# A change to a kernel

A Trainium2 kernel in raw Bass. Each change is traced through the code before it is run; then its result is given, and at the end why.

## The inputs

The reference program's inputs, by name, type and shape:

~~~text
x: float32 [128, 64, 256]
cond_256: float32 [128, 64]
L0_cond_weight: float32 [256]
L0_cond_bias: float32 [256]
L0_cond_lin_w: float32 [256, 64]
L0_cond_lin_b: float32 [256]
L1_cond_attn_gamma_w: float32 [256, 64]
L1_cond_attn_beta_w: float32 [256, 64]
L1_cond_W_q: float32 [256, 256]
L1_cond_W_k: float32 [256, 256]
L1_cond_W_v: float32 [256, 256]
L1_cond_W_o: float32 [256, 256]
L1_cond_attn_alpha_w: float32 [256, 64]
L1_cond_ffn_gamma_w: float32 [256, 64]
L1_cond_ffn_beta_w: float32 [256, 64]
L1_cond_gate_w: float32 [1024, 256]
L1_cond_hidden_w: float32 [1024, 256]
L1_cond_out_w: float32 [256, 1024]
L1_cond_out_b: float32 [256]
L1_cond_ffn_alpha_w: float32 [256, 64]
~~~

## The kernel

This version passes the check below. Parts that the changes do not touch are left out, as marked.

~~~python
from contextlib import ExitStack
import concourse.bass as bass
from concourse import mybir
ALU = mybir.AluOpType
ACT = mybir.ActivationFunctionType
F32 = mybir.dt.float32
F32R = mybir.dt.float32r
AX_X = mybir.AxisListType.X
P = 128
BATCH, SEQ, D = 128, 64, 256
HEADS, DH, HID, COND = 16, 16, 1024, 64
TOKENS = BATCH * SEQ
KT = D // P
HT = HID // P
BLK = 512
TILES = BLK // P
NBLK = TOKENS // BLK
PART = BLK // 2
PSEQ = PART // SEQ
NPART = 2 * NBLK
HALF = P // 2
NC = 4
VW = 2 * DH
SCALE = (HEADS / D) ** 0.5
ROOT_D = D ** -0.5
LN_EPS, RMS_EPS = 1e-5, 1e-6
SHIFT, A_GAMMA, A_BETA, A_ALPHA, F_GAMMA, F_BETA, F_ALPHA = range(7)
WQ, WK, WV, WO = range(4)
LN_W, LN_B, LIN_B, OUT_B = range(4)
RES = 5
FFN_AT = 12
FIRST_SLOT = -8
FFN_STEPS = 4 * NPART
LAST_SLOT = FFN_AT + FFN_STEPS + 2
SPLITS = {-4: (0, 2), -3: (4,), -2: (6,), 1: (5,), 3: (7,), 6: (8,), 9: (1,), 11: (3,), 12: (9,), 13: (10,), 14: (11,)}
SPLIT_ORDER = [c for chunks in SPLITS.values() for c in chunks]
OUT_W_AT = -3
QUAD = 32
def conditioned_block(nc, x, cond_t, mod_w, feat_vecs, attn_w, gate_w, hidden_w, out_w, identity, head_mask, out_t):
    with ExitStack() as ctx:
        def sb(name, shape, dt=F32):
            return ctx.enter_context(nc.sbuf_tensor(name, shape, dt))
        def sem(name):
            return ctx.enter_context(nc.semaphore(name))
        psum = ctx.enter_context(nc.psum_tensor("psum", [P, 8, BLK], F32))
        bank = [psum[:, i] for i in range(8)]
        gate_bank, hidden_bank, y_bank = bank[0], bank[1], bank[2]
        norm_bank, work = bank[1], bank[7]
        turn_bank = [work, gate_bank]
        score_bank = bank[3:7]
        scores = [psum[:, 3:7, 2 * i * P:(2 * i + 1) * P].rearrange("p r (a k) -> p r a k", k=SEQ) for i in range(2)]
        attended_t = psum[:, 3:7, P:2 * P].rearrange("p s (h t) -> p h s t", h=2)
        mod = sb("mod", [P, 7, KT, BATCH])
        vecs = sb("vecs", [P, 4, KT])
        w_sq = sb("w_sq", [P, KT])
        ident = sb("ident", [P, P])
        warm = sb("warm", [P, 2])
        minus_half = sb("minus_half", [P, TILES])
# ... lines 59 to 77 left out
        xn_hi = sb("xn_hi", [P, KT, PART], F32R)
        xn_lo = sb("xn_lo", [P, KT, PART], F32R)
        q_heads = sb("q_heads", [P, 2, KT, PSEQ, SEQ])
        w_raw = sb("w_raw", [P, 4 * KT * D])
        k_heads = sb("k_heads", [P, 2, KT, PSEQ, 2 * SEQ])
        v_diag = sb("v_diag", [P, 2, PSEQ, 2 * NC, VW])
        least = [sb(f"least{i}", [P, 8]) for i in range(2)]
        row_sum = [sb(f"row_sum{i}", [P, 8]) for i in range(2)]
        inv_sum = [sb(f"inv_sum{i}", [P, 8]) for i in range(2)]
        probs = [sb(f"probs{i}", [P, 8 * SEQ]) for i in range(2)]
        probsT = [sb(f"probsT{i}", [P, NC * P]) for i in range(2)]
        att_hi = sb("att_hi", [P, 2, PART], F32R)
        att_lo = sb("att_lo", [P, 2, PART], F32R)
        gated_a = sb("gated_a", [P, KT, PART])
        squares_f = sb("squares_f", [P, KT, PART])
        square_sum_f = sb("square_sum_f", [P, PART])
        normed_f = sb("normed_f", [P, KT, PART])
        xf_hi = [sb(f"xf_hi{i}", [P, KT, PART], F32R) for i in range(2)]
        xf_lo = [sb(f"xf_lo{i}", [P, KT, PART], F32R) for i in range(2)]
# ... lines 97 to 103 left out
        mod_stage = k_heads[0:COND].rearrange("p a b c d -> p (a b c d)")
        cond_sb = probs[0]
        loaded, mod_loaded, attn_loaded = sem("loaded"), sem("mod_loaded"), sem("attn_loaded")
        half_loaded, rest_loaded = sem("half_loaded"), sem("rest_loaded")
# ... lines 108 to 115 left out
        x_normed, x_turned, res_made = sem("x_normed"), sem("x_turned"), sem("res_made")
# ... lines 117 to 119 left out
        gamma_a, scaled_a, xn_a = sem("gamma_a"), sem("scaled_a"), sem("xn_a")
        hi_a, lo_a = sem("hi_a"), sem("lo_a")
        k_mm, k_out, q_mm, q_out, v_mm, v_out = (sem("k_mm"), sem("k_out"), sem("q_mm"), sem("q_out"),
                                                 sem("v_mm"), sem("v_out"))
        scored, least_made = sem("scored"), sem("least_made")
        scores_read, exp_made = sem("scores_read"), sem("exp_made")
        sum_made, inv_sum_made, probs_made = sem("sum_made"), sem("inv_sum_made"), sem("probs_made")
        probs_turned, probsT_out, attended = sem("probs_turned"), sem("probsT_out"), sem("attended")
        att_hi_made, att_lo_made, wo_mm = sem("att_hi_made"), sem("att_lo_made"), sem("wo_mm")
        gated_a_made, resid_made = sem("gated_a_made"), sem("resid_made")
# ... lines 130 to 135 left out
        block = ctx.enter_context(nc.Block())
        def is_part(m):
            return 0 <= m < NPART
        def is_seq(g):
            return 0 <= g < BATCH
        def is_step(f):
            return 0 <= f < FFN_STEPS
        def wide(g):
            return g < FFN_AT
        def is_group(grp):
            return is_part(grp + 2) or is_part(grp - 2)
        def norm_step(s):
            return 3 if s in (-2, -1) else s % PSEQ
        def split_no(c):
            return SPLIT_ORDER.index(c) + 1
        def norm_cols(grp, n):
            return slice(0 if is_part(grp + 2) else 2 * n, 4 * n if is_part(grp - 2) else 2 * n)
        def part_mod(row, m):
            return mod[:, row, :, m * PSEQ:(m + 1) * PSEQ].unsqueeze(3).broadcast_to([P, KT, PSEQ, SEQ])
        def kt_mod(row, kt, m):
            return mod[:, row, kt, m * PSEQ:(m + 1) * PSEQ].unsqueeze(2).broadcast_to([P, PSEQ, SEQ])
        def by_seq(ap):
            return ap.rearrange("p (s t) -> p s t", t=SEQ)
        def kt_by_seq(ap):
            return ap.rearrange("p k (s t) -> p k s t", t=SEQ)
        def res_part(m):
            return x_res[:, m // 2 % RES, :, m % 2 * PART:(m % 2 + 1) * PART]
        def proj_bank(w, m):
            return y_bank if m == 0 and w in (WQ, WV) else work
        def by_kt(ap):
            return ap.rearrange("p (k c) -> p k c", k=KT)
        def mod_bank(i, width):
            return bank[(0, 2, 3, 4)[i // 4]][:, i % 4 * P:i % 4 * P + width]
        def split_cols(w, i):
            return w[:, i].rearrange("p k d -> p (k d)")
        def raw_weight(i):
            return w_raw[:, i * KT * D:(i + 1) * KT * D]
        def ffn_cols(w, c):
            return w[:].rearrange("p w c -> p (w c)")[:, c * BLK:(c + 1) * BLK]
        def raw_cols(c):
            return ffn_raw[c // 4][:, c % 4 * BLK:(c % 4 + 1) * BLK]
        @block.sync
        def _(sp):
            def load_x(b):
                sp.dma_start(xin[b % 2][:], x[b * BLK:(b + 1) * BLK, :].rearrange("(t p) d -> p t d", p=P)
                             ).then_inc(x_loaded[b % 2], 16)
            def load_half(i):
                sp.dma_start(xin[0][:, 2 * i:2 * i + 2], x[i * PART:(i + 1) * PART, :].rearrange("(t p) d -> p t d", p=P)
                             ).then_inc(half_loaded if i == 0 else x_loaded[0], 16)
            def load_mod(first, last, signal):
                sp.dma_start(mod_stage[:, first * D:last * D].rearrange("p (w d) -> p w d", d=D),
                             mod_w[first:last].rearrange("w c d -> c w d")).then_inc(signal, 16)
            def store(m):
                sp.wait_ge(y_made, m + 1)
                sp.dma_start(out_t.rearrange("(k p) c -> p k c", p=P)[:, :, m * PART:(m + 1) * PART], res_part(m)
                             ).then_inc(stored[m // 2 % RES], 16)
# ... lines 192 to 223 left out
        def _(pe):
            def three_pass(out, stat_hi, stat_lo, mov_hi, mov_lo, first, last):
                pe.matmul(out, stat_hi, mov_hi, start=first, stop=False)
                pe.matmul(out, stat_hi, mov_lo, start=False, stop=False)
                return pe.matmul(out, stat_lo, mov_hi, start=False, stop=last)
            def modulation(first, rows):
                for i in range(first * KT, (first + rows) * KT):
                    row, kt = i // KT, i % KT
                    mm = pe.matmul(mod_bank(i, P), mod_stage[:, row * D + kt * P:row * D + (kt + 1) * P],
                                   cond_sb[0:COND, 0:BATCH], start=True, stop=True)
                mm.then_inc(mod_mm, 1)
            def norm_bank_read(j, grp):
                if j == 0 and is_part(grp + 2):
                    pe.wait_ge(res_made, 2 * (grp + 2) + 2)
                if j == 1 and is_group(grp):
                    pe.wait_ge(ms_read, grp + 3)
                if j == 2 and is_part(grp + 2):
                    pe.wait_ge(scaled_a, grp + 3)
                if j == 2 and is_part(grp - 2):
                    pe.wait_ge(scaled_f, grp - 1)
            def norm_bank_free(s):
                norm_bank_read(norm_step(s - 1), (s - 1) // PSEQ)
                if s - FFN_AT >= 1:
                    pe.wait_ge(prod_made, min(s - FFN_AT, FFN_STEPS))
            def turn_x(m):
                pe.wait_ge(x_normed, m + 1)
                for i in range(2):
                    for kt in range(KT):
                        mm = pe.transpose(norm_bank[:, kt * PART + i * P:kt * PART + (i + 1) * P],
                                          xin[m // 2 % 2][:, m % 2 * 2 + i, kt * P:(kt + 1) * P], ident[:])
                mm.then_inc(x_turned, 1)
            def turn_squares(grp):
                if is_part(grp + 2):
                    pe.wait_ge(sq_sum_a, grp + 3)
                    for i in range(2):
                        mm = pe.transpose(norm_bank[:, i * P:(i + 1) * P], square_sum_a[:, i * P:(i + 1) * P], ident[:])
                if is_part(grp - 2):
                    pe.wait_ge(sq_sum_f, grp - 1)
                    for i in range(2):
                        mm = pe.transpose(norm_bank[:, (2 + i) * P:(3 + i) * P], square_sum_f[:, i * P:(i + 1) * P], ident[:])
                mm.then_inc(ms_mm, 1)
            def spread_inverses(grp):
                pe.wait_ge(inv_made, grp + 3)
                cols = norm_cols(grp, 1)
                for i in range(cols.start, cols.stop):
                    mm = pe.transpose(norm_bank[:, i * P:(i + 1) * P], mean_sq[:, i:i + 1].broadcast_to([P, P]),
                                      ident[:])
                mm.then_inc(inv_spread, 1)
            def project(w, m):
                out = proj_bank(w, m)
                for mt in range(KT):
                    for kt in range(KT):
                        mm = three_pass(out[:, mt * PART:(mt + 1) * PART], w_hi[:, w, kt, mt * P:(mt + 1) * P],
                                        w_lo[:, w, kt, mt * P:(mt + 1) * P], xn_hi[:, kt], xn_lo[:, kt],
                                        kt == 0, kt == KT - 1)
                return mm
            def keys(m):
                if m == 0:
                    pe.wait_ge(w_lo_made, 4)
                pe.wait_ge(lo_a, m + 1)
                if m >= 3:
                    pe.wait_ge(gated_a_made, m - 2)
                elif m == 2:
                    pe.wait_ge(v_out, m)
                elif m == 1:
                    pe.wait_ge(k_out, m)
                project(WK, m).then_inc(k_mm, 1)
            def queries(m):
                if m >= 1:
                    pe.wait_ge(k_out, m + 1)
                project(WQ, m).then_inc(q_mm, 1)
            def values(m):
                pe.wait_ge(q_out, m + 1)
                for t in range(2):
                    tok = slice(t * P, (t + 1) * P)
                    for kt in range(KT):
                        mm = three_pass(proj_bank(WV, m)[:, t * D:(t + 1) * D], xn_hi[:, kt, tok], xn_lo[:, kt, tok],
                                        w_hi[:, WV, kt], w_lo[:, WV, kt], kt == 0, kt == KT - 1)
                mm.then_inc(v_mm, 1)
            def attention_out(m):
                pe.wait_ge(att_lo_made, m + 1)
                pe.wait_ge(v_out, min(m + 3, NPART))
                if m + 3 > NPART:
                    pe.wait_ge(gated_a_made, m)
                for mt in range(KT):
                    for hh in range(2):
                        mm = three_pass(work[:, mt * PART:(mt + 1) * PART], w_hi[:, WO, hh, mt * P:(mt + 1) * P],
                                        w_lo[:, WO, hh, mt * P:(mt + 1) * P], att_hi[:, hh], att_lo[:, hh],
                                        hh == 0, hh == 1)
                mm.then_inc(wo_mm, 1)
            def score_banks_free(s):
                if is_seq(s - 1):
                    pe.wait_ge(scores_read, s)
                if s % PSEQ == 0 and is_part(s // PSEQ - 2):
                    pe.wait_ge(att_lo_made, s // PSEQ - 1)
            def score(g):
# ... lines 320 to 324 left out
                for kt in range(KT):
                    for r in range(4):
                        rows = slice(r * QUAD, (r + 1) * QUAD)
                        mm = pe.matmul(score_bank[r][kt * SEQ:(kt + 1) * SEQ, g % 2 * 2 * P:(g % 2 * 2 + 1) * P], q_heads[rows, m % 2, kt, j],
                                       k_heads[rows, m % 2, kt, j], start=True, stop=True)
                mm.then_inc(scored, 1)
            def turn_bank_free(g):
                grp = (g + 2) // PSEQ
                if g % 2 == 1:
                    if g + 1 - FFN_AT >= 1:
                        pe.wait_ge(act_made, g + 1 - FFN_AT)
                elif g == 0:
                    pe.wait_ge(k_out, 2)
                elif g == 2:
                    pe.wait_ge(v_out, 2)
                elif g % PSEQ == 2:
                    pe.wait_ge(gated_a_made, grp - 1)
                elif is_part(grp + 1):
                    pe.wait_ge(q_out, grp + 2)
                if g >= 2:
                    pe.wait_ge(probsT_out, g - 1)
            def turn_probs(g):
                pe.wait_ge(probs_made, g + 1)
                turn_bank_free(g)
                for r in range(4):
                    mm = pe.transpose(turn_bank[g % 2][:, r * P:(r + 1) * P], probs[g % 2][:, r * P:(r + 1) * P],
                                      ident[:])
                mm.then_inc(probs_turned, 1)
            def turn_copied(s):
                if s % 2 == 0 and is_seq(s - 2):
                    pe.wait_ge(probsT_out, s - 1)
            def times_values(g):
                m, j = g // PSEQ, g % PSEQ
                if j == 0:
                    pe.wait_ge(v_out, m + 1)
                pe.wait_ge(probsT_out, g + 1)
                for hh in range(2):
                    for c in range(NC):
                        at = (2 * hh + c % 2) * P + c // 2 * SEQ
                        mm = pe.matmul(score_bank[j][c * VW:(c + 1) * VW, (2 + hh) * SEQ:(3 + hh) * SEQ],
                                       v_diag[:, m % 2, j, 2 * c + hh], probsT[g % 2][:, at:at + SEQ],
                                       start=True, stop=True)
                mm.then_inc(attended, 1)
            def up(out, which, t, m):
                for kt in range(KT):
                    cols = slice(kt * HID + t * P, kt * HID + (t + 1) * P)
                    mm = three_pass(out, ffn_hi[:, which, cols], ffn_lo[:, which, cols], xf_hi[m % 2][:, kt],
                                    xf_lo[m % 2][:, kt], kt == 0, kt == KT - 1)
                return mm
            def gate(f):
                m, q = f // PSEQ, f % PSEQ
# ... lines 376 to 383 left out
                if f % 2 == 0 and is_seq(f + FFN_AT - 1):
                    pe.wait_ge(probsT_out, f + FFN_AT)
                for u in range(2):
                    mm = up(gate_bank[:, u * PART:(u + 1) * PART], 0, 2 * q + u, m)
                mm.then_inc(gate_mm, 1)
            def hidden(f):
                m, q = f // PSEQ, f % PSEQ
                if f >= 1:
                    pe.wait_ge(prod_made, f)
                norm_bank_read(norm_step(f + FFN_AT), (f + FFN_AT) // PSEQ)
                for u in range(2):
                    mm = up(hidden_bank[:, u * PART:(u + 1) * PART], 1, 2 * q + u, m)
                mm.then_inc(hidden_mm, 1)
            def down(f):
                m, q = f // PSEQ, f % PSEQ
# ... lines 399 to 403 left out
                for mt in range(KT):
                    for u in range(2):
                        cols = slice((2 * q + u) * D + mt * P, (2 * q + u) * D + (mt + 1) * P)
                        tok = slice(u * PART, (u + 1) * PART)
                        out = y_bank[:, mt * PART:(mt + 1) * PART]
                        hi = prod_hi[f % 2][:, tok]
                        pe.matmul(out, ffn_hi[:, 2, cols], hi, start=q == 0 and mt == 0 and u == 0, stop=False)
                        pe.matmul(out, ffn_hi[:, 2, cols], prod_lo[f % 2][:, tok], start=False, stop=False)
                        mm = pe.matmul(out, ffn_lo[:, 2, cols], hi, start=False,
                                       stop=q == 3 and mt == KT - 1 and u == 1)
                mm.then_inc(out_mm, 1)
            pe.wait_ge(mod_loaded, 16 * 2)
            modulation(SHIFT, 2)
            pe.wait_ge(loaded, 16 * 3)
            pe.wait_ge(consts_set, 1)
            for s in range(FIRST_SLOT, LAST_SLOT):
                grp, j, f = s // PSEQ, s % PSEQ, s - FFN_AT
                if s % 2 == 0:
                    for g in (s - 2, s - 1):
                        if is_seq(g):
                            turn_probs(g)
                    score_banks_free(s)
                    for g in (s - 4, s - 3):
                        if is_seq(g):
                            times_values(g)
                    for g in (s, s + 1):
                        if is_seq(g):
                            score(g)
                if s == 0:
                    spread_inverses(-1)
                    values(0)
                    norm_bank_read(2, -1)
                if s % 2 == 0 or s < 0:
                    norm_bank_free(s)
# ... lines 438 to 454 left out
                    queries(grp + 1)
                if s == FIRST_SLOT + 5:
                    turn_squares(grp)
                if j == 2 and 2 <= grp + 1 < NPART:
                    values(grp + 1)
                if s == 1:
                    keys(1)
                if s == 2:
                    queries(1)
                if s == 3:
                    values(1)
                if j == 3 and is_part(grp - 1):
                    attention_out(grp - 1)
                if j == 1 and is_group(grp) and s >= 0:
                    norm_bank_free(s)
                    turn_squares(grp)
                if is_step(f):
                    gate(f)
                    hidden(f)
# ... lines 474 to 476 left out
        def _(dve):
            def token_stats(b, t):
                if t == 0:
                    dve.wait_ge(x_loaded[b % 2], 16 * (b // 2 + 1))
                    if b >= 1:
                        dve.wait_ge(var_made, b + 1)
                op = dve.bn_stats(stats[:, t], xin[b % 2][:, t])
                if t == TILES - 1:
                    op.then_inc(stats_made, 1)
# ... lines 486 to 500 left out
            def half_stats(i):
                dve.wait_ge(half_loaded if i == 0 else x_loaded[0], 16)
                for t in (2 * i, 2 * i + 1):
                    op = dve.bn_stats(stats[:, t], xin[0][:, t])
                op.then_inc(stats_made, 1)
                merge_stats(0, i + 1, slice(2 * i, 2 * i + 2))
            def normalise_half(b, i, no):
                dve.wait_ge(rstd_made, no)
                for t in (2 * i, 2 * i + 1):
                    op = dve.tensor_scalar(xin[b][:, t], xin[b][:, t], mean[b][:, t:t + 1], rstd[b][:, t:t + 1],
                                           ALU.subtract, ALU.mult)
                op.then_inc(x_normed, 1)
# ... lines 513 to 524 left out
                                             op0=ALU.mult, op1=ALU.add).then_inc(res_made, 1)
            def find_least(g):
                dve.wait_ge(scored, g + 2 - g % 2)
                if g >= 2:
                    dve.wait_ge(scores_read, g - 1)
                dve.tensor_reduce(least[g % 2][:].rearrange("p (r a) -> p r a", r=4), scores[g % 2], AX_X, ALU.min
                                  ).then_inc(least_made, 1)
            def centre(g):
                dve.wait_ge(least_made, g + 1)
                if g >= 2:
                    dve.wait_ge(probs_turned, g - 1)
                dve.tensor_tensor(probs[g % 2][:].rearrange("p (r a k) -> p r a k", r=4, k=SEQ), scores[g % 2],
                                  least[g % 2][:].rearrange("p (r a) -> p r a", r=4).unsqueeze(3)
                                  .broadcast_to([P, 4, 2, SEQ]), ALU.subtract).then_inc(scores_read, 1)
            def invert_sums(g):
                if wide(g):
                    dve.wait_ge(exp_made, sum(wide(i) for i in range(g + 1)))
                else:
                    dve.wait_ge(scores_read, g + 1)
                dve.tensor_reduce(row_sum[g % 2][:], probs[g % 2][:].rearrange("p (h k) -> p h k", k=SEQ), AX_X,
                                  ALU.add).then_inc(sum_made, 1)
                dve.wait_ge(sum_made, g + 1)
                if g >= 2:
                    dve.wait_ge(probs_made, g - 1)
                dve.reciprocal(inv_sum[g % 2][:], row_sum[g % 2][:]).then_inc(inv_sum_made, 1)
            def attended_lo(m):
                dve.wait_ge(att_hi_made, m + 1)
                dve.tensor_tensor(kt_by_seq(att_lo[:]), attended_t, kt_by_seq(att_hi[:].bitcast(F32)), ALU.subtract
                                  ).then_inc(att_lo_made, 1)
            def gate_attention(m):
                if m == 0:
                    dve.wait_ge(mod_out, 4)
                dve.wait_ge(wo_mm, m + 1)
                if m >= 1:
                    dve.wait_ge(resid_made, m)
                dve.tensor_tensor(kt_by_seq(gated_a[:]), kt_by_seq(by_kt(work)), part_mod(A_ALPHA, m), ALU.mult
                                  ).then_inc(gated_a_made, 1)
            def mean_squares_out(grp):
# ... lines 563 to 570 left out
            def scale_by_rms(normed, first):
                return dve.tensor_tensor(normed[:], normed[:],
                                         norm_bank[:, first:first + PART].unsqueeze(1).broadcast_to([P, KT, PART]),
                                         ALU.mult)
            def scale_a(m):
                dve.wait_ge(inv_spread, m + 1)
                dve.wait_ge(gamma_a, m + 1)
                scale_by_rms(normed_a, 0).then_inc(scaled_a, 1)
            def scale_f(m):
                dve.wait_ge(inv_spread, m + 5)
                dve.wait_ge(gamma_f, m + 1)
                scale_by_rms(normed_f, PART).then_inc(scaled_f, 1)
            def ffn_split_lo(m):
                dve.wait_ge(hi_f, m + 1)
                dve.tensor_tensor(xf_lo[m % 2][:], normed_f[:], xf_hi[m % 2][:].bitcast(F32), ALU.subtract
                                  ).then_inc(lo_f, 1)
            def activate(f):
                dve.wait_ge(tanh_made, f + 1)
                if f >= 1:
                    dve.wait_ge(prod_made, f)
                dve.scalar_tensor_tensor(out=act_gate, in0=tanh[:], scalar=1.0, in1=gate_bank,
                                         op0=ALU.add, op1=ALU.mult).then_inc(act_made, 1)
            def product(f):
                dve.wait_ge(act_made, f + 1)
                dve.wait_ge(hidden_mm, f + 1)
                if f >= 1:
                    dve.wait_ge(prod_lo_made, f)
                dve.tensor_tensor(prod, hidden_bank, act_gate, ALU.mult).then_inc(prod_made, 1)
            def product_lo(f):
                dve.wait_ge(prod_hi_made, f + 1)
                if f >= 2:
                    dve.wait_ge(out_mm, f - 1)
                dve.tensor_tensor(prod_lo[f % 2][:], prod, prod_hi[f % 2][:].bitcast(F32), ALU.subtract
                                  ).then_inc(prod_lo_made, 1)
            def gate_part(m, mt):
                return dve.scalar_tensor_tensor(out=by_seq(gated_f[:, mt]),
                                                in0=by_seq(y_bank[:, mt * PART:(mt + 1) * PART]),
                                                scalar=vecs[:, OUT_B, mt:mt + 1], in1=kt_mod(F_ALPHA, mt, m),
                                                op0=ALU.add, op1=ALU.mult)
            def gate_ffn(m):
                dve.wait_ge(out_mm, PSEQ * (m + 1))
                if m >= 1:
                    dve.wait_ge(y_made, m)
                for mt in range(KT):
                    op = gate_part(m, mt)
                op.then_inc(gated_f_made, 1)
# ... lines 617 to 624 left out
            def split_ffn_weights(c):
                dve.wait_ge(ffn_hi_made, split_no(c))
                dve.scalar_tensor_tensor(out=ffn_cols(ffn_lo, c), in0=raw_cols(c), scalar=1.0 if c < 8 else 0.5,
                                         in1=ffn_cols(ffn_hi, c).bitcast(F32), op0=ALU.mult, op1=ALU.subtract
                                         ).then_inc(ffn_lo_made, 1)
            def split_attention_weights(w):
                dve.wait_ge(w_hi_made, w + 1)
                dve.tensor_tensor(split_cols(w_lo, w), raw_weight(w), split_cols(w_hi, w).bitcast(F32), ALU.subtract
                                  ).then_inc(w_lo_made, 1)
# ... lines 634 to 648 left out
            for s in range(FIRST_SLOT, LAST_SLOT):
                grp, j, f = s // PSEQ, s % PSEQ, s - FFN_AT
                if j == 1 and 0 <= grp - 4 < NPART - 1:
                    gate_ffn(grp - 4)
# ... lines 653 to 657 left out
                    product_lo(f - 1)
                if s % 2 == 0:
                    for g in (s, s + 1):
                        if is_seq(g):
                            find_least(g)
                            if wide(g):
                                centre(g)
                    if s == 0:
                        scale_a(1)
                    for g in (s, s + 1):
                        if is_seq(g) and wide(g):
                            invert_sums(g)
                if s == FIRST_SLOT + 2:
                    scale_a(0)
                if j == 0 and is_part(grp + 2):
                    make_residual(grp + 2)
                if j == 2 and s >= 0 and is_part(grp + 2):
                    scale_a(grp + 2)
                if j == 2 and is_part(grp - 2):
                    scale_f(grp - 2)
                if is_seq(s) and not wide(s):
                    invert_sums(s)
                if j == 2 and is_part(grp - 1):
                    attended_lo(grp - 1)
                if j == 3 and is_part(grp - 1):
                    gate_attention(grp - 1)
                if s == FIRST_SLOT + 1:
                    normalise_half(0, 1, 2)
                    split_attention_weights(WQ)
                    split_attention_weights(WK)
# ... lines 688 to 709 left out
        def _(act):
            def square_a(m):
                act.wait_ge(res_made, 2 * m + 2)
                if m >= 1:
                    act.wait_ge(sq_sum_a, m)
                act.activation(squares_a[:], res_part(m), ACT.Square, scale=ROOT_D).then_inc(squared_a, 1)
            def square_f(m):
                act.wait_ge(resid_made, m + 1)
                if m >= 1:
                    act.wait_ge(sq_sum_f, m)
                act.activation(squares_f[:], res_part(m), ACT.Square, scale=ROOT_D).then_inc(squared_f, 1)
            def split_hi_a(m):
                act.wait_ge(xn_a, m + 1)
                if m >= 1:
                    act.wait_ge(v_mm, m)
                act.activation(xn_hi[:], normed_a[:], ACT.Copy).then_inc(hi_a, 1)
            def split_hi_f(m):
                act.wait_ge(xn_f, m + 1)
                if m >= 2:
                    act.wait_ge(hidden_mm, PSEQ * (m - 1))
                act.activation(xf_hi[m % 2][:], normed_f[:], ACT.Copy).then_inc(hi_f, 1)
            def keys_out(m):
                act.wait_ge(k_mm, m + 1)
                if m >= 2:
                    act.wait_ge(scored, PSEQ * (m - 1))
                for a in range(2):
                    op = act.activation(k_heads[:, m % 2, :, :, a * SEQ:(a + 1) * SEQ], kt_by_seq(by_kt(work)),
                                        ACT.Copy, scale=pair[:, a:a + 1])
                op.then_inc(k_out, 1)
            def queries_out(m):
                act.wait_ge(q_mm, m + 1)
                if m >= 2:
                    act.wait_ge(scored, PSEQ * (m - 1))
                act.activation(q_heads[:, m % 2].rearrange("p k s t -> p (k s t)"), proj_bank(WQ, m), ACT.Copy, scale=-SCALE
                               ).then_inc(q_out, 1)
            def values_out(m):
                act.wait_ge(v_mm, m + 1)
                if m >= 2:
                    act.wait_ge(attended, PSEQ * (m - 1))
                for s in range(2):
                    for ho in range(2):
                        src = proj_bank(WV, m)[s * HALF:(s + 1) * HALF].rearrange("p (t c w) -> p t c w", t=2, w=VW)
                        dst = v_diag[ho * HALF:(ho + 1) * HALF, m % 2].rearrange("p (t s) c w -> p t s c w", s=2)
                        op = act.activation(dst[:, :, s, :, ho * DH:(ho + 1) * DH],
                                            src[:, :, :, ho * DH:(ho + 1) * DH], ACT.Copy)
                op.then_inc(v_out, 1)
            def score_minima_found(g):
                act.wait_ge(least_made, g + 2)
                if wide(g):
                    act.wait_ge(scores_read, g + 2)
            def exponentials(g):
                if wide(g):
                    act.wait_ge(scores_read, g + 1)
                    act.activation(probs[g % 2][:], probs[g % 2][:], ACT.Exp, scale=-1.0).then_inc(exp_made, 1)
                    return
                score_minima_found(g - g % 2)
                if g % PSEQ == 3 and is_part(g // PSEQ - 1):
                    act.wait_ge(att_lo_made, g // PSEQ)
                if g >= 2:
                    act.wait_ge(probs_turned, g - 1)
                for h in range(8):
                    op = act.activation(probs[g % 2][:, h * SEQ:(h + 1) * SEQ], scores[g % 2][:, h // 2, h % 2], ACT.Exp,
                                        bias=least[g % 2][:, h:h + 1], scale=-1.0)
                op.then_inc(scores_read, 1)
            def probs_out(g):
                act.wait_ge(probs_turned, g + 1)
                if g >= 2:
                    act.wait_ge(attended, g - 1)
                act.activation(probsT[g % 2][:], turn_bank[g % 2], ACT.Copy).then_inc(probsT_out, 1)
            def attended_hi(m):
                g = PSEQ * (m + 1) + 2
                act.wait_ge(attended, PSEQ * (m + 1))
                if is_seq(g):
                    score_minima_found(g)
                if m >= 1:
                    act.wait_ge(wo_mm, m)
                act.activation(kt_by_seq(att_hi[:]), attended_t, ACT.Copy).then_inc(att_hi_made, 1)
            def half_tanh(f):
                act.wait_ge(gate_mm, f + 1)
                if f >= 1:
                    act.wait_ge(act_made, f)
                act.activation(tanh[:], gate_bank, ACT.Tanh, scale=0.5).then_inc(tanh_made, 1)
            def product_hi(f):
                act.wait_ge(prod_made, f + 1)
                if f >= 2:
                    act.wait_ge(out_mm, f - 1)
                act.activation(prod_hi[f % 2][:], prod, ACT.Copy).then_inc(prod_hi_made, 1)
            def split_ffn_weights(c):
                if c == 0:
                    act.wait_ge(ffn_loaded, 32)
                if c == 8:
                    act.wait_ge(out_w_loaded, 16)
                act.activation(ffn_cols(ffn_hi, c), raw_cols(c), ACT.Copy,
                               scale=1.0 if c < 8 else 0.5).then_inc(ffn_hi_made, 1)
            def mod_rows(rows, first):
                width = (rows.stop - rows.start) * KT * P
                act.activation(mod[:, rows].rearrange("p w k s -> p (w k s)"), mod_bank(first, width), ACT.Copy
                               ).then_inc(mod_out, 1)
            def split_attention_weights():
                act.wait_ge(attn_loaded, 16)
                for w in (WQ, WK, WV, WO):
                    act.activation(split_cols(w_hi, w), raw_weight(w), ACT.Copy).then_inc(w_hi_made, 1)
            act.wait_ge(consts_set, 1)
            act.activation(warm[:, 1:2], warm[:, 0:1], ACT.Tanh)
# ... lines 814 to 816 left out
                op = act.activation(mod[:, SHIFT, kt], mod_bank(kt, P), ACT.Tanh, bias=vecs[:, LIN_B, kt:kt + 1])
            op.then_inc(mod_out, 1)
            mod_rows(slice(A_GAMMA, A_GAMMA + 1), 2)
            act.wait_ge(v_cleared, 1)
            act.wait_ge(pairs_made, 1)
            for s in range(FIRST_SLOT, LAST_SLOT):
                grp, j, f = s // PSEQ, s % PSEQ, s - FFN_AT
                if s % 2 == 0:
                    for g in (s - 2, s - 1):
                        if is_seq(g):
                            probs_out(g)
                if j == 0 and is_part(grp - 2):
                    square_f(grp - 2)
                if s == FIRST_SLOT or s == FIRST_SLOT + PSEQ:
                    square_a(grp + 2)
                if s == FIRST_SLOT:
                    split_attention_weights()
                    act.wait_ge(mod_mm, 2)
                    mod_rows(slice(A_BETA, A_ALPHA + 1), 4)
                if s == FIRST_SLOT + 3:
                    split_hi_a(0)
                    act.wait_ge(mod_mm, 3)
                    act.activation(mod[:, F_GAMMA:F_BETA + 1].rearrange("p w k s -> p (w k s)"),
                                   mod_bank(8, 4 * P), ACT.Copy)
                    mod_rows(slice(F_ALPHA, F_ALPHA + 1), 12)
                if s % 2 == 0 and is_seq(s):
                    exponentials(s)
                    if wide(s + 1):
                        exponentials(s + 1)
                if s == 0:
                    split_hi_a(1)
                    values_out(0)
                if j == 0 and s >= 0 and is_part(grp + 2):
                    square_a(grp + 2)
                if j == 2 and is_part(grp - 1):
                    attended_hi(grp - 1)
                for c in SPLITS.get(s, ()):
                    if s < 0:
                        split_ffn_weights(c)
                if j == 0 and is_part(grp + 1) and grp != 0:
                    keys_out(grp + 1)
                if j == 1 and is_part(grp + 1) and grp != 0:
                    queries_out(grp + 1)
                if j == 2 and 2 <= grp + 1 < NPART:
                    values_out(grp + 1)
                if s == 1:
                    keys_out(1)
                if s == 2:
                    queries_out(1)
                if j == 3 and s >= 0 and is_part(grp + 2):
                    split_hi_a(grp + 2)
                if j == 3 and is_part(grp - 2):
                    split_hi_f(grp - 2)
                if s == 3:
                    values_out(1)
                if is_step(f):
                    half_tanh(f)
                if s % 2 == 0 and is_seq(s + 1) and not wide(s + 1):
                    exponentials(s + 1)
                if is_step(f):
# ... lines 877 to 881 left out
        def _(pool):
            def token_rstd(b):
                pool.wait_ge(var_made, b + 2)
                pool.tensor_tensor(rstd[b % 2][:], rstd[b % 2][:], minus_half[:], ALU.pow).then_inc(rstd_made, 1)
            def half_rstd(i):
                tiles = slice(2 * i, 2 * i + 2)
                pool.wait_ge(var_made, i + 1)
                pool.tensor_tensor(rstd[0][:, tiles], rstd[0][:, tiles], minus_half[:, tiles], ALU.pow
                                   ).then_inc(rstd_made, 1)
            def inverse_rms(grp):
                pool.wait_ge(ms_out, grp + 3)
                cols = norm_cols(grp, 1)
                pool.tensor_tensor(mean_sq[:, cols], mean_sq[:, cols], minus_half[:, cols], ALU.pow
                                   ).then_inc(inv_made, 1)
            def sum_squares_a(m):
                pool.wait_ge(squared_a, m + 1)
                if m >= 1:
                    pool.wait_ge(ms_mm, m)
                pool.tensor_tensor(square_sum_a[:], squares_a[:, 0], squares_a[:, 1], ALU.add).then_inc(sq_sum_a, 1)
            def sum_squares_f(m):
                pool.wait_ge(squared_f, m + 1)
                if m >= 1:
                    pool.wait_ge(ms_mm, m + 4)
                pool.tensor_tensor(square_sum_f[:], squares_f[:, 0], squares_f[:, 1], ALU.add).then_inc(sq_sum_f, 1)
            def apply_gamma_a(m):
                if m == 0:
                    pool.wait_ge(mod_out, 2)
                pool.wait_ge(res_made, 2 * m + 2)
                if m >= 1:
                    pool.wait_ge(lo_a, m)
                pool.tensor_tensor(kt_by_seq(normed_a[:]), kt_by_seq(res_part(m)), part_mod(A_GAMMA, m), ALU.mult
                                   ).then_inc(gamma_a, 1)
            def apply_beta_a(m):
                if m == 0:
                    pool.wait_ge(mod_out, 3)
                pool.wait_ge(scaled_a, m + 1)
                pool.tensor_tensor(kt_by_seq(normed_a[:]), kt_by_seq(normed_a[:]), part_mod(A_BETA, m), ALU.add
                                   ).then_inc(xn_a, 1)
            def split_lo_a(m):
                pool.wait_ge(hi_a, m + 1)
                pool.tensor_tensor(xn_lo[:], normed_a[:], xn_hi[:].bitcast(F32), ALU.subtract).then_inc(lo_a, 1)
            def apply_gamma_f(m):
                if m == 0:
                    pool.wait_ge(mod_out, 4)
                pool.wait_ge(resid_made, m + 1)
                if m >= 1:
                    pool.wait_ge(lo_f, m)
                pool.tensor_tensor(kt_by_seq(normed_f[:]), kt_by_seq(res_part(m)), part_mod(F_GAMMA, m), ALU.mult
                                   ).then_inc(gamma_f, 1)
            def apply_beta_f(m):
                pool.wait_ge(scaled_f, m + 1)
                pool.tensor_tensor(kt_by_seq(normed_f[:]), kt_by_seq(normed_f[:]), part_mod(F_BETA, m), ALU.add
                                   ).then_inc(xn_f, 1)
            def normalise_tokens(b, t):
                if t == 0:
                    pool.wait_ge(rstd_made, b + 2)
                op = pool.tensor_scalar(xin[b % 2][:, t], xin[b % 2][:, t], mean[b % 2][:, t:t + 1],
                                        rstd[b % 2][:, t:t + 1], ALU.subtract, ALU.mult)
                if t % 2 == 1:
                    op.then_inc(x_normed, 1)
            def normalise_probs(g):
                pool.wait_ge(inv_sum_made, g + 1)
                by_head = probs[g % 2][:].rearrange("p (h k) -> p h k", k=SEQ)
                pool.tensor_tensor(by_head, by_head, inv_sum[g % 2][:].unsqueeze(2).broadcast_to([P, 8, SEQ]), ALU.mult
                                   ).then_inc(probs_made, 1)
            def add_attention(m):
                pool.wait_ge(gated_a_made, m + 1)
                pool.tensor_tensor(res_part(m), res_part(m), gated_a[:], ALU.add).then_inc(resid_made, 1)
            def add_ffn(m):
                pool.wait_ge(gated_f_made, m + 1)
                pool.tensor_tensor(res_part(m), res_part(m), gated_f, ALU.add).then_inc(y_made, 1)
            pool.memset(warm[:], 1.0 / D)
            pool.memset(minus_half[:], -0.5).then_inc(consts_set, 1)
            pool.memset(v_diag[:], 0.0).then_inc(v_cleared, 1)
            pool.wait_ge(consts_set, 1)
            half_rstd(0)
            for s in range(FIRST_SLOT, LAST_SLOT):
                grp, j, f = s // PSEQ, s % PSEQ, s - FFN_AT
                if s == 0:
                    apply_beta_a(1)
                for g in (s, s + 1):
                    if s % 2 == 0 and is_seq(g) and wide(g):
                        normalise_probs(g)
                if s == 0:
                    split_lo_a(1)
                if s == FIRST_SLOT or s == FIRST_SLOT + PSEQ:
                    sum_squares_a(grp + 2)
                    if s == FIRST_SLOT:
                        half_rstd(1)
                    apply_gamma_a(grp + 2)
                if j == 0 and is_part(grp - 2):
                    sum_squares_f(grp - 2)
                    apply_gamma_f(grp - 2)
                if j == 0 and s >= 0 and is_part(grp + 2):
                    apply_gamma_a(grp + 2)
                    sum_squares_a(grp + 2)
                if j == 1 and is_group(grp):
                    inverse_rms(grp)
                if j == 2 and is_part(grp - 2):
                    apply_beta_f(grp - 2)
                if j == 2 and is_part(grp + 2) and s != -2:
                    apply_beta_a(grp + 2)
                if is_seq(s) and not wide(s):
                    normalise_probs(s)
                if j == 3 and is_part(grp + 2) and s != -1:
                    split_lo_a(grp + 2)
                if j == 3 and is_part(grp - 1):
                    add_attention(grp - 1)
                if j == 0 and grp % 2 == 1 and 1 <= (grp + 3) // 2 < NBLK:
                    token_rstd((grp + 3) // 2)
# ... lines 992 to 995 left out
def kernel(**inputs):
# ... lines 997 to 1024 left out
    for name, v in arrays.items():
        v = np.ascontiguousarray(v)
        feeds[f"{name}_dram"] = v
        args.append(nc.dram_tensor(f"{name}_dram", v.shape, mb.dt.from_np(v.dtype), kind="ExternalInput").ap())
    args.append(nc.dram_tensor("out_t_dram", (D, TOKENS), F32, kind="ExternalOutput").ap())
# ... lines 1030 to 1034 left out
~~~

## The check

Each version is built for the chip and then run in the instruction-level simulator with its race detector on. The run must end, and the outputs must be finite and agree with the reference within bounds. A version can fail by a data race, a semaphore race, a deadlock, NaN or inf, wrong values, a read of memory that it has not written, or a refusal by the build. The simulator fills memory that was never written with NaN and refuses most reads of bytes that still belong to an earlier tile.

## Change 1, to the kernel above

~~~diff
--- before.py
+++ after.py
@@ -46,7 +46,6 @@
         bank = [psum[:, i] for i in range(8)]
         gate_bank, hidden_bank, y_bank = bank[0], bank[1], bank[2]
         norm_bank, work = bank[1], bank[7]
-        turn_bank = [work, gate_bank]
         score_bank = bank[3:7]
         scores = [psum[:, 3:7, 2 * i * P:(2 * i + 1) * P].rearrange("p r (a k) -> p r a k", k=SEQ) for i in range(2)]
         attended_t = psum[:, 3:7, P:2 * P].rearrange("p s (h t) -> p h s t", h=2)
@@ -84,7 +83,7 @@
         least = [sb(f"least{i}", [P, 8]) for i in range(2)]
         row_sum = [sb(f"row_sum{i}", [P, 8]) for i in range(2)]
         inv_sum = [sb(f"inv_sum{i}", [P, 8]) for i in range(2)]
-        probs = [sb(f"probs{i}", [P, 8 * SEQ]) for i in range(2)]
+        probs = [sb(f"probs{i}", [P, 8 * SEQ]) for i in range(4)]
         probsT = [sb(f"probsT{i}", [P, NC * P]) for i in range(2)]
         att_hi = sb("att_hi", [P, 2, PART], F32R)
         att_lo = sb("att_lo", [P, 2, PART], F32R)
@@ -142,6 +141,8 @@
             return 0 <= f < FFN_STEPS
         def wide(g):
             return g < FFN_AT
+        def turn_bank(g):
+            return gate_bank if g % 2 else y_bank if wide(g) else work
         def is_group(grp):
             return is_part(grp + 2) or is_part(grp - 2)
         def norm_step(s):
@@ -242,7 +243,7 @@
                 if j == 2 and is_part(grp - 2):
                     pe.wait_ge(scaled_f, grp - 1)
             def norm_bank_free(s):
-                norm_bank_read(norm_step(s - 1), (s - 1) // PSEQ)
+                norm_bank_read(2 if s in (4, 8) else norm_step(s - 1), (s - 1) // PSEQ)
                 if s - FFN_AT >= 1:
                     pe.wait_ge(prod_made, min(s - FFN_AT, FFN_STEPS))
             def turn_x(m):
@@ -334,9 +335,9 @@
                     if g + 1 - FFN_AT >= 1:
                         pe.wait_ge(act_made, g + 1 - FFN_AT)
                 elif g == 0:
-                    pe.wait_ge(k_out, 2)
-                elif g == 2:
-                    pe.wait_ge(v_out, 2)
+                    pe.wait_ge(v_out, 1)
+                elif wide(g):
+                    pass
                 elif g % PSEQ == 2:
                     pe.wait_ge(gated_a_made, grp - 1)
                 elif is_part(grp + 1):
@@ -347,11 +348,11 @@
                 pe.wait_ge(probs_made, g + 1)
                 turn_bank_free(g)
                 for r in range(4):
-                    mm = pe.transpose(turn_bank[g % 2][:, r * P:(r + 1) * P], probs[g % 2][:, r * P:(r + 1) * P],
+                    mm = pe.transpose(turn_bank(g)[:, r * P:(r + 1) * P], probs[g % 4][:, r * P:(r + 1) * P],
                                       ident[:])
                 mm.then_inc(probs_turned, 1)
             def turn_copied(s):
-                if s % 2 == 0 and is_seq(s - 2):
+                if s % 2 == 0 and is_seq(s - 2) and not wide(s - 2):
                     pe.wait_ge(probsT_out, s - 1)
             def times_values(g):
                 m, j = g // PSEQ, g % PSEQ
@@ -420,7 +421,7 @@
                 grp, j, f = s // PSEQ, s % PSEQ, s - FFN_AT
                 if s % 2 == 0:
                     for g in (s - 2, s - 1):
-                        if is_seq(g):
+                        if is_seq(g) and not wide(s):
                             turn_probs(g)
                     score_banks_free(s)
                     for g in (s - 4, s - 3):
@@ -461,6 +462,9 @@
                     keys(1)
                 if s == 2:
                     queries(1)
+                if s % 2 == 0 and 0 < s < FFN_AT:
+                    turn_probs(s - 2)
+                    turn_probs(s - 1)
                 if s == 3:
                     values(1)
                 if j == 3 and is_part(grp - 1):
@@ -531,9 +535,9 @@
                                   ).then_inc(least_made, 1)
             def centre(g):
                 dve.wait_ge(least_made, g + 1)
-                if g >= 2:
-                    dve.wait_ge(probs_turned, g - 1)
-                dve.tensor_tensor(probs[g % 2][:].rearrange("p (r a k) -> p r a k", r=4, k=SEQ), scores[g % 2],
+                if g >= 4:
+                    dve.wait_ge(probs_turned, g - 3)
+                dve.tensor_tensor(probs[g % 4][:].rearrange("p (r a k) -> p r a k", r=4, k=SEQ), scores[g % 2],
                                   least[g % 2][:].rearrange("p (r a) -> p r a", r=4).unsqueeze(3)
                                   .broadcast_to([P, 4, 2, SEQ]), ALU.subtract).then_inc(scores_read, 1)
             def invert_sums(g):
@@ -541,7 +545,7 @@
                     dve.wait_ge(exp_made, sum(wide(i) for i in range(g + 1)))
                 else:
                     dve.wait_ge(scores_read, g + 1)
-                dve.tensor_reduce(row_sum[g % 2][:], probs[g % 2][:].rearrange("p (h k) -> p h k", k=SEQ), AX_X,
+                dve.tensor_reduce(row_sum[g % 2][:], probs[g % 4][:].rearrange("p (h k) -> p h k", k=SEQ), AX_X,
                                   ALU.add).then_inc(sum_made, 1)
                 dve.wait_ge(sum_made, g + 1)
                 if g >= 2:
@@ -664,9 +668,6 @@
                                 centre(g)
                     if s == 0:
                         scale_a(1)
-                    for g in (s, s + 1):
-                        if is_seq(g) and wide(g):
-                            invert_sums(g)
                 if s == FIRST_SLOT + 2:
                     scale_a(0)
                 if j == 0 and is_part(grp + 2):
@@ -675,6 +676,9 @@
                     scale_a(grp + 2)
                 if j == 2 and is_part(grp - 2):
                     scale_f(grp - 2)
+                for g in (s, s + 1):
+                    if s % 2 == 0 and is_seq(g) and wide(g):
+                        invert_sums(g)
                 if is_seq(s) and not wide(s):
                     invert_sums(s)
                 if j == 2 and is_part(grp - 1):
@@ -760,22 +764,21 @@
             def exponentials(g):
                 if wide(g):
                     act.wait_ge(scores_read, g + 1)
-                    act.activation(probs[g % 2][:], probs[g % 2][:], ACT.Exp, scale=-1.0).then_inc(exp_made, 1)
+                    act.activation(probs[g % 4][:], probs[g % 4][:], ACT.Exp, scale=-1.0).then_inc(exp_made, 1)
                     return
                 score_minima_found(g - g % 2)
                 if g % PSEQ == 3 and is_part(g // PSEQ - 1):
                     act.wait_ge(att_lo_made, g // PSEQ)
-                if g >= 2:
-                    act.wait_ge(probs_turned, g - 1)
+                act.wait_ge(probs_turned, g - 3)
                 for h in range(8):
-                    op = act.activation(probs[g % 2][:, h * SEQ:(h + 1) * SEQ], scores[g % 2][:, h // 2, h % 2], ACT.Exp,
+                    op = act.activation(probs[g % 4][:, h * SEQ:(h + 1) * SEQ], scores[g % 2][:, h // 2, h % 2], ACT.Exp,
                                         bias=least[g % 2][:, h:h + 1], scale=-1.0)
                 op.then_inc(scores_read, 1)
             def probs_out(g):
                 act.wait_ge(probs_turned, g + 1)
                 if g >= 2:
                     act.wait_ge(attended, g - 1)
-                act.activation(probsT[g % 2][:], turn_bank[g % 2], ACT.Copy).then_inc(probsT_out, 1)
+                act.activation(probsT[g % 2][:], turn_bank(g), ACT.Copy).then_inc(probsT_out, 1)
             def attended_hi(m):
                 g = PSEQ * (m + 1) + 2
                 act.wait_ge(attended, PSEQ * (m + 1))
@@ -823,9 +826,9 @@
                 grp, j, f = s // PSEQ, s % PSEQ, s - FFN_AT
                 if s % 2 == 0:
                     for g in (s - 2, s - 1):
-                        if is_seq(g):
+                        if is_seq(g) and not wide(s):
                             probs_out(g)
-                if j == 0 and is_part(grp - 2):
+                if j == 0 and is_part(grp - 2) and not wide(s):
                     square_f(grp - 2)
                 if s == FIRST_SLOT or s == FIRST_SLOT + PSEQ:
                     square_a(grp + 2)
@@ -848,6 +851,8 @@
                     values_out(0)
                 if j == 0 and s >= 0 and is_part(grp + 2):
                     square_a(grp + 2)
+                if j == 0 and is_part(grp - 2) and wide(s):
+                    square_f(grp - 2)
                 if j == 2 and is_part(grp - 1):
                     attended_hi(grp - 1)
                 for c in SPLITS.get(s, ()):
@@ -863,6 +868,9 @@
                     keys_out(1)
                 if s == 2:
                     queries_out(1)
+                if s % 2 == 0 and 0 < s < FFN_AT:
+                    probs_out(s - 2)
+                    probs_out(s - 1)
                 if j == 3 and s >= 0 and is_part(grp + 2):
                     split_hi_a(grp + 2)
                 if j == 3 and is_part(grp - 2):
@@ -941,7 +949,7 @@
                     op.then_inc(x_normed, 1)
             def normalise_probs(g):
                 pool.wait_ge(inv_sum_made, g + 1)
-                by_head = probs[g % 2][:].rearrange("p (h k) -> p h k", k=SEQ)
+                by_head = probs[g % 4][:].rearrange("p (h k) -> p h k", k=SEQ)
                 pool.tensor_tensor(by_head, by_head, inv_sum[g % 2][:].unsqueeze(2).broadcast_to([P, 8, SEQ]), ALU.mult
                                    ).then_inc(probs_made, 1)
             def add_attention(m):
@@ -959,6 +967,10 @@
                 grp, j, f = s // PSEQ, s % PSEQ, s - FFN_AT
                 if s == 0:
                     apply_beta_a(1)
+                if j == 0 and 0 <= s < FFN_AT:
+                    sum_squares_a(grp + 2)
+                if j == 2 and 0 <= s < FFN_AT:
+                    apply_beta_a(grp + 2)
                 for g in (s, s + 1):
                     if s % 2 == 0 and is_seq(g) and wide(g):
                         normalise_probs(g)
@@ -974,12 +986,13 @@
                     apply_gamma_f(grp - 2)
                 if j == 0 and s >= 0 and is_part(grp + 2):
                     apply_gamma_a(grp + 2)
-                    sum_squares_a(grp + 2)
+                    if not wide(s):
+                        sum_squares_a(grp + 2)
                 if j == 1 and is_group(grp):
                     inverse_rms(grp)
                 if j == 2 and is_part(grp - 2):
                     apply_beta_f(grp - 2)
-                if j == 2 and is_part(grp + 2) and s != -2:
+                if j == 2 and is_part(grp + 2) and s != -2 and not 0 <= s < FFN_AT:
                     apply_beta_a(grp + 2)
                 if is_seq(s) and not wide(s):
                     normalise_probs(s)
~~~

### Trace

1. The diff in order.
 - `turn_bank` stops being a list and becomes a function: odd g uses `gate_bank` (bank 0), even g < 12 uses `y_bank` (bank 2), later even g uses `work` (bank 7).
 - `probs` goes from 2 to 4 buffers, and its indices become `g % 4`.
 - `norm_bank_free` takes the step-2 wait at s = 4 and 8.
 - `turn_bank_free` waits `v_out` 1 for g = 0 and nothing special for other wide even g.
 - `turn_copied` skips wide sequences.
 - PE turns of sequences 0..9 move to the end part of slots 2..10.
 - `centre` waits `probs_turned` g-3 from g = 4; non-wide `exponentials` also waits g-3.
 - `invert_sums` moves behind `make_residual`, `scale_a` and `scale_f`.
 - ACT `probs_out` moves later in wide slots, and so does `square_f`.
 - Pool `sum_squares_a` and `apply_beta_a` move ahead of `normalise_probs` in wide slots.

2. Does `y_bank` still hold something when g = 0 is turned? At m = 0, Q and V are projected there. `values(0)` waits `q_out` 1, and `turn_probs(0)` now waits `v_out` 1, which `values_out(0)` posts after reading. Modulation in bank 2 precedes both. For g = 2, `if g >= 2: pe.wait_ge(probsT_out, g - 1)` gives 1, so `probs_out(0)` has read the bank. For g = 10 it gives 9, so `probs_out(8)` has read. The distance of two holds for both parities.

3. Can `down(0)` meet `probs_out(10)` in bank 2? `down` is partly left out. `gate(0)` is on the same PE queue ahead of it and waits `probsT_out` f + 12 = 12, which covers `probs_out(10)` and `probs_out(11)`. That wait protects bank 0 as well as bank 2.

4. Bank 7 must survive the dropped waits. `queries(1)` waits `k_out` 2, `values(1)` waits `q_out` 2, `keys(2)` waits `v_out` 2 and `keys(3)` waits `gated_a_made` 1. No turn uses `work` until g = 12 at s = 14, where `(g + 2) // PSEQ` is 3 and the wait is `q_out` 5. `turn_copied(14)` tests g = 12, which is not wide, so its wait exists from the first use on.

5. Norm bank: the old `v_out` 2 wait carried more than its name. `values_out(1)` follows `split_hi_a(2)`, which waits `xn_a` 3, behind `scaled_a` 3. With the turn moved, what frees bank 1 at s = 4? `norm_bank_read(2, 0)` now waits `scaled_a` 3, which is `scale_a(2)`. At s = 8 it waits 4, which is `scale_a(3)`. At s = 12, PE has passed `attention_out(1)` at s = 11, waiting `att_lo_made` 2; that increment follows `scale_a(4)` and `scale_f(0)` on DVE, and the Trainium skill calls the VectorE queue strict FIFO. The moved `invert_sums(10)` and `probs_made` 11 also follow both scales.

6. Four `probs` buffers. `centre(0..3)` write all 512 columns of fresh buffers. `centre(4)` waits `probs_turned` 1, so `turn_probs(0)` has read `probs[0]`. `exponentials(12)` waits 9, so `turn_probs(8)` is done. Exp, reduction, normalisation and transpose all use `g % 4`, so no reader keeps the old index. `cond_sb` remains `probs[0]`, read before any centre.

7. Deadlock, s = 0. Pool runs `apply_beta_a(1)`, then `sum_squares_a(2)` waiting `squared_a` 3. ACT reaches `square_a(2)` after both exponentials, `split_hi_a(1)` and `values_out(0)`. DVE runs `centre`, `scale_a(1)`, then `make_residual(2)`, then inversion. The residual needs PE's `turn_x(2)`, which depends on no probability of this slot. `make_residual` is partly left out; in the base, Pool's same-slot `sum_squares_a(2)` already needed it, so its normalised tokens cannot come later on Pool. The chain ends without `probs_made`.

8. Deadlock, s = 2, 4, 6. At s = 2, PE scores 2 and 3, spreads the inverses, runs `queries(1)`, then turns 0 and 1; ACT runs `queries_out(1)` before `probs_out(0)`, so the orders match. Pool's early `apply_beta_a(2)` needs `scale_a(2)`, whose `inv_made` comes from Pool at s = 1. At s = 4, `times_values(0)` needs `probsT_out` 1 from s = 2; `probs_out(3)` needs `attended` 2, issued on PE before turn 3. At s = 6, `centre(7)` needs `probs_turned` 4 from s = 4, and `attended_hi(0)` needs `attended` 4, with values 2 and 3 first in that PE slot. Nothing waits backwards.

9. Last wide slots. At s = 8, `square_a(4)` precedes `square_f(0)` on ACT, and Pool takes `sum_squares_a(4)` before the probabilities and `sum_squares_f(0)` after; `turn_squares(2)` waits both sums in slot 9. At s = 10, `scale_f(0)` has `gamma_f` 1 from s = 8. At s = 12, PE and ACT turn and copy 10 and 11 first, as before, and `exponentials(12)` follows.

10. Does `row_sum` lose protection? Formerly `centre(g)` waited for turn g-2, hence for `reciprocal(g-2)`. At s = 2, `scale_a(2)` waits `gamma_a` 3, posted by Pool after its waits on `inv_sum_made`, so the old read is closed. At s = 6 and 10 the same path serves. At s = 4 and 8 only `make_residual`, partly left out, could add a wait. Both instructions are on DVE: reciprocal(2) reads and a later reduce(4) writes. The skill's VectorE page says the next op does not start until the pipe empties; its warning concerns a write then a read. An earlier read is therefore finished. `activate` waiting `prod_made` shows the author sometimes guards this case explicitly, so some doubt stays.

11. `inv_sum` is still guarded by `probs_made` g-1. In the narrow phase, ACT runs `probs_out(s - 2)` and `probs_out(s - 1)` before the exponentials, so the weaker g-3 wait loses nothing for `row_sum`.

12. Space: two more [128, 512] fp32 buffers add 4096 bytes per partition. Allocations among the left-out lines prevent a total, so this is a residual build risk. Operands are legal: PE writes bank 2, ACT reads it, and Pool touches only SBUF.

13. Weighing: no certain fault follows. The riskiest new access is the even turn into `y_bank`, closed by `v_out` 1, `probsT_out` g-1 and `gate(0)`'s wait of 12. A detector that is strict about same-engine `row_sum` reuse, or SBUF space, would be the next concern. The forecast is a pass.

Verdict before the run: it passes the check (chance of passing: 75 in 100).

### Result

The version passed the check.

## Why change 1 passed

A near version failed with a data race:

~~~text
PsumBankConflict: PSUM bank conflict (core 0): PE WRITE(psum) and the earlier DVE READ(psum) both use PSUM bank 1, partitions 0-31, and nothing orders them: the earlier instruction is DVE instruction #80 and engine PE is only synchronized with DVE instructions through #79.
Prior Instruction I-11250 : DVE TensorTensor wait:S[gamma_a]>=3 out=[dt.float32@normed_a_set:[[512, 128], [1, 512]]] in=[dt.float32@normed_a_set:[[512, 128], [1, 512]], dt.float32@psum_set+512:[[4096, 128], [0, 2], [1, 256]]] op=AluOpType.mult  update:S[scaled_a]++1
[cut]
~~~

From that version to this one:

~~~diff
--- before.py
+++ after.py
@@ -244,5 +244,5 @@
                     pe.wait_ge(scaled_f, grp - 1)
             def norm_bank_free(s):
-                norm_bank_read(norm_step(s - 1), (s - 1) // PSEQ)
+                norm_bank_read(2 if s in (4, 8) else norm_step(s - 1), (s - 1) // PSEQ)
                 if s - FFN_AT >= 1:
                     pe.wait_ge(prod_made, min(s - FFN_AT, FFN_STEPS))
~~~

The weakest place is bank 1 (`norm_bank`) at s = 4. `scale_a(2)` on DVE reads it at s = 2, and PE's next writes there must follow that read.

In the kernel before the change PE opened slot 4 with `turn_probs(2)`, whose `pe.wait_ge(v_out, 2)` also covered `scale_a(2)`: ACT issues `values_out(1)` after `split_hi_a(2)`, which waits `xn_a` 3, behind `scaled_a` 3. This change removes that wait and moves the turn to the end of the slot.

In the near version `norm_bank_free(4)` calls `norm_bank_read(3, 0)`, which matches no branch and waits for nothing. Its message names the read: a TensorTensor with `wait:S[gamma_a]>=3`, updating `scaled_a`, so `scale_a(2)`, with PE synchronized one DVE instruction short. The PE write's own line is cut; a write at s = 4 through the left-out lines is likely.

Now `norm_bank_read(2, 0)` waits `scaled_a` 3. At s = 8 it waits 4, but `attention_out(0)` at s = 7 already waits `att_lo_made` 1, issued on DVE after `scale_a(3)`. The s = 8 wait alone is not run.

The deciding rule is in the message and the Trainium skill's PSUM page: accesses by two engines to one bank and quadrant need ordering.

On a chip. No chip run of this version is shown, and a pass in the simulator leaves that open.

The trace in hindsight. Step 5 decided it: it found that `v_out` 2 "carried more than its name" and closed s = 4 with `scaled_a` 3, the very wait the near version lacks. Step 13 named the `y_bank` turn as riskiest; the near run failed in bank 1.

Step 10 is false in "At s = 4 and 8 only `make_residual`, partly left out, could add a wait". `invert_sums(3)` waits `sum_made` 4, from reduce(3), which is queued behind reciprocal(2) on in-order DVE; `invert_sums(7)` waits 8 likewise. The pipe-empties rule that step 10 cites also has an exception on the same page, for a next op that is not held, so that rule alone does not show the read finished; the `sum_made` wait does.

Step 7 leaned partly on left-out `make_residual`, step 3 on `down`, step 8 on left-out inverse spreading, and step 12 could not total the space. The pass settles the `row_sum` doubt for the checker and the space doubt for the build.

To carry over. When a wait is removed or moved later on an engine's queue, list the other engines' reads it ordered indirectly, and check that each later write to those PSUM banks on that engine still has a wait covering them.
